# A change to a kernel

A Trainium2 kernel in Tile for eight cores. Each change is traced through the code before it is run; then its result is given, and at the end why.

## The inputs

From the reference program:

~~~python
kernel_name = 'mk_conv_seq_d2_conv_nchw64_dc40f8'
~~~

The reference program's inputs, by name, type and shape, before any split over the cores:

~~~text
x: bfloat16 [4, 64, 80, 80]
L0_conv_mask: bfloat16 [1, 1, 80, 80]
L1_conv_mask: bfloat16 [1, 1, 80, 80]
~~~

## The kernel

This version passes the check below.

~~~python
import numpy as np
import ml_dtypes
import concourse.bass as bass
import concourse.tile as tile
from concourse import mybir
from concourse.libnrt import PhysicalAddress, get_dma_mask_from_physical, logical_to_physical_core_id
from concourse.kernels.custom_comms.operand import DstId, remote_transfer
BF = mybir.dt.bfloat16
F32 = mybir.dt.float32
ACTF = mybir.ActivationFunctionType
ALU = mybir.AluOpType
AX = mybir.AxisListType
ET = mybir.EngineType
PSUM = bass.MemoryType.PSUM
W = 41
M0 = 42
FL = 1888
NT = 13
SC = 10.0
ESC = 1e-4
GRP = [list(range(8))]
CH = [(0, 7), (7, 14)]
SEG = [(0, 6), (6, 11)]
XO = M0 + 42
def input_shard_spec():
    return {"x": ("core_a", None, None, None)}
def _tables():
    offs = [dy * W + dx for dy in (-1, 0, 1) for dx in (-1, 0, 1)]
    band = np.zeros((3, 128, 128), np.float32)
    for k in (-1, 0, 1):
        for m in range(128):
            for d in offs:
                r = m + d - 128 * k
                if 0 <= r < 128:
                    band[k + 1, r, m] = 1.0
    valid = np.zeros((128, 14), np.float32)
    for t in range(14):
        for p in range(128):
            y, x = divmod(128 * t + p, W)
            valid[p, t] = 0.0 if (y < 40 and x < 40) else -30000.0
    flags = np.zeros((8, 128, 1), np.float32)
    flags[3::4] = -30000.0
    return band, valid, flags
def _route(arm, peers, per):
    ps = arm.pa.phys
    base = arm.logical - arm.logical % 8
    taken, res = 0, []
    for r in peers:
        pd = logical_to_physical_core_id(base + r, arm.node_id_4, trn_type="TRN2")
        free = get_dma_mask_from_physical(ps, pd) & ~taken
        mine = [e for e in range(16) if free >> e & 1][:per]
        assert len(mine) == per, (ps, pd, per)
        m = sum(1 << e for e in mine)
        taken |= m
        res.append((PhysicalAddress.from_phys(pd), m))
    return res
def _engines(arm, src, dst):
    base = arm.logical - arm.logical % 8
    a = logical_to_physical_core_id(base + src, arm.node_id_4, trn_type="TRN2")
    b = logical_to_physical_core_id(base + dst, arm.node_id_4, trn_type="TRN2")
    return bin(get_dma_mask_from_physical(a, b)).count("1")
def kernel(tc, ins, outs):
    nc = tc.nc
    x = ins["x"]
    out = outs[0]
    band_np, valid_np, flags_np = _tables()
    d_id = nc.inline_tensor(np.eye(128).astype(ml_dtypes.bfloat16))
    d_cst = nc.inline_tensor(np.concatenate([valid_np, band_np[0], band_np[1], band_np[2]], axis=1).astype(np.float32))
    d_flag = nc.inline_tensor(flags_np.reshape(8 * 128, 1))
    pid = nc.partition_id()
    q = pid % 4
    with tc.tile_pool(name="const", bufs=1) as cp, \
         tc.tile_pool(name="img", bufs=1) as ip, \
         tc.tile_pool(name="small", bufs=2) as sp, \
         tc.tile_pool(name="pg", bufs=3, space=PSUM) as pg, \
         tc.tile_pool(name="po", bufs=1, space=PSUM) as po, \
         tc.tile_pool(name="pm", bufs=2, space=PSUM) as pm, \
         tc.manual_schedule():
        def rows41(ap, r0, n):
            return ap[:, M0 + W * r0: M0 + W * (r0 + n)].rearrange("p (a b) -> p a b", b=W)
        XX = ip.tile([128, 2, 40, 80], BF, name="XX")
        YO = [XX, ip.tile([128, 2, 40, 80], BF, name="XX2")]
        nc.sync.dma_start(XX[0:64, 0, 0:20], x[0, :, 0:40:2, :])
        nc.scalar.dma_start(XX[0:64, 0, 20:40], x[0, :, 40:80:2, :])
        nc.scalar.preload_act_table_set("natural_log_exp_and_others")
        identB = cp.tile([128, 128], BF, name="identB")
        nc.gpsimd.dma_start(identB[:], d_id[:, :])
        C = cp.tile([128, 398], F32, name="C")
        nc.gpsimd.dma_start(C[:], d_cst[:, :])
        flag = cp.tile([128, 1], F32, name="flag")
        nc.gpsimd.dma_start(flag[:], d_flag[bass.ds(pid * 128, 128), :])
        vbias = C[:, 0:14]
        bandF = [C[:, 14 + 128 * k:142 + 128 * k] for k in range(3)]
        PBs = [[ip.tile([128, FL], BF, name=f"PB{b}{v}") for v in range(2)] for b in range(2)]
        FFs = [ip.tile([128, 4, FL], BF, name=f"FF{b}") for b in range(2)]
        bTs = [ip.tile([128, 14, 2, 128], BF, name=f"bT{b}") for b in range(2)]
        def segs(nm):
            return [[ip.tile([128, 14, r1 - r0, 42], BF, name=f"{nm}{b}{k}") for k, (r0, r1) in enumerate(SEG)] for b in range(2)]
        As, Bs, Ds = segs("A"), segs("B"), segs("D")
        Rs = [ip.tile([128, 11, 42], BF, name=f"R{b}") for b in range(2)]
        PLs = [ip.tile([128, 2, 451], BF, name=f"PL{b}") for b in range(2)]
        def zero_pb(e, b, v):
            P_ = PBs[b][v]
            e.memset(P_[:, 0:M0 + W], 0.0)
            e.memset(P_[:, M0 + 40 * W:FL], 0.0)
            c = 40 if v == 1 else 0
            e.memset(rows41(P_[:], 1, 39)[:, :, c:c + 1], 0.0)
        def zero_ff(e, b):
            e.memset(FFs[b][64:128, 0, FL - 1:FL], 0.0)
            e.memset(FFs[b][64:128, 1, FL - 41:FL], 0.0)
        zero_pb(nc.vector, 0, 1)
        zero_ff(nc.vector, 0)
        ones32 = cp.tile([128, 32], BF, name="ones32")
        nc.vector.memset(ones32[:], 1.0)
        o32 = cp.tile([128, 128], BF, name="o32")
        nc.vector.memset(o32[:], 0.125)
        tiny = cp.tile([128, 1], F32, name="tiny")
        nc.vector.memset(tiny[:], 1e-20)
        zero_pb(nc.vector, 1, 1)
        zero_ff(nc.vector, 1)
        zero_pb(nc.gpsimd, 0, 0)
        zero_pb(nc.gpsimd, 1, 0)
        def zero_a(b):
            for k in range(2):
                nc.gpsimd.memset(As[b][k][:, :, :, 0:1], 0.0)
                nc.gpsimd.memset(As[b][k][:, :, :, 41:42], 0.0)
        def zero_n(b):
            nc.gpsimd.memset(Rs[b][:], 0.0)
            for k in range(2):
                nc.gpsimd.memset(Bs[b][k][0:41, 0], 0.0)
                nc.gpsimd.memset(Bs[b][k][:, 13], 0.0)
                nc.gpsimd.memset(Ds[b][k][0:1, 0], 0.0)
                for t0, _ in CH:
                    nc.gpsimd.memset(Ds[b][k][:, t0, 0, 0:1], 0.0)
            nc.gpsimd.memset(PLs[b][:], 0.0)
        def dei(eng, b, v, h, r0, n):
            P_ = PBs[b][v]
            eng(rows41(P_[64 * h:64 * h + 64], r0 + h, n)[:, :, (1 - v):(1 - v) + 40], XX[64 * h:64 * h + 64, b, r0:r0 + n, (1 - v):80:2])
        xs = [None, None]
        Zps = [None, None]
        def PF(b, dqs, early):
            FF, PB, bT = FFs[b], PBs[b], bTs[b]
            f = PB[1][0:64]
            dqs[0].dma_start(FF[64:128, 0, 0:FL - 1], PB[1][0:64, 1:FL])
            dqs[1].dma_start(FF[64:128, 1, 0:FL - W], PB[1][0:64, W:FL])
            dqs[2].dma_start(FF[0:64, 2, bass.ds(q * 410 + XO, 451)], PB[1][0:64, bass.ds(q * 410 + XO, 451)])
            if early:
                nc.gpsimd.tensor_copy(FF[0:64, 1], f)
            else:
                dqs[2].dma_start(FF[0:64, 1], f)
                dqs[2].dma_start(FF[0:64, 3], f)
            C2 = sp.tile([128, 16], F32, name="C2")
            nc.vector.memset(C2[:], 0.0)
            sq = sp.tile([128, 14, 64], F32, name="sq")
            pts = []
            for h in range(2):
                pt = pm.tile([128, 8, 128], BF, name="pt", tag="pm")
                pts.append(pt)
                lo, hi = 7 * h, 7 * h + 7
                for t in range(lo, hi):
                    nc.tensor.transpose(pt[:, t - lo, 0:64], PB[1][0:64, M0 + 128 * t:M0 + 128 * t + 128], identB[0:64, 0:64])
                nc.scalar.activation(sq[:, lo:hi], pt[:, 0:7, 0:64], ACTF.Square)
                if h == 1 and early:
                    nc.vector.tensor_copy(FF[0:64, 0], f)
                yield
            for h in range(2):
                lo, hi = 7 * h, 7 * h + 7
                nc.vector.reduce_sum(C2[:, 1 + lo:1 + hi], sq[:, lo:hi], axis=AX.X)
                nc.scalar.copy(bT[:, lo:hi, 1, 0:64], pts[h][:, 0:7, 0:64])
                yield
            if not early:
                nc.vector.tensor_copy(FF[0:64, 0], f)
            pn = pm.tile([128, 512], F32, name="pn", tag="pm")
            for k in range(3):
                nc.tensor.matmul(pn[:, 0:14], bandF[k], C2[:, k:k + 14], start=(k == 0), stop=(k == 2))
            yield
            n2 = sp.tile([128, 14], F32, name="n2")
            nc.vector.tensor_scalar(n2[:], pn[:, 0:14], ESC * ESC, None, op0=ALU.max)
            y0 = sp.tile([128, 14], F32, name="y0")
            nc.scalar.activation(y0[:], n2[:], ACTF.Ln)
            nc.scalar.activation(y0[:], y0[:], ACTF.Exp, scale=-0.5)
            if early:
                nc.scalar.copy(FF[0:64, 3], f)
            yield
            ta = sp.tile([128, 14], F32, name="ta")
            nc.vector.scalar_tensor_tensor(ta[:], n2[:], -0.5, y0[:], op0=ALU.mult, op1=ALU.mult)
            nc.vector.tensor_tensor(ta[:], ta[:], y0[:], op=ALU.mult)
            nc.vector.scalar_tensor_tensor(y0[:], ta[:], 1.5, y0[:], op0=ALU.add, op1=ALU.mult)
            yield
            xn = sp.tile([128, 14], F32, name="xn")
            nc.vector.tensor_tensor(xn[:], n2[:], y0[:], op=ALU.mult)
            sl = sp.tile([128, 14], F32, name="sl")
            xhl = sp.tile([128, 4, 14], BF, name="xhl")
            nc.vector.tensor_copy(xhl[:, 0], xn[:])
            nc.vector.tensor_copy(xhl[:, 2:4], xn[:].unsqueeze(1).broadcast_to([128, 2, 14]))
            nc.vector.tensor_tensor(xhl[:, 1], xn[:], xhl[:, 0], op=ALU.subtract)
            nc.vector.tensor_scalar(sl[:], y0[:], SC, None, op0=ALU.mult)
            xs[b] = sl
            yield
            xp = pm.tile([56, 1024], BF, name="xp", tag="pm")
            nc.tensor.transpose(xp[:, 0:128], xhl[:].rearrange("p a b -> p (a b)"), identB[:])
            xr = sp.tile([56, 2, 128], BF, name="xr")
            nc.vector.tensor_scalar(xr[:, 1, :], xp[:, 0:128], -1.0, None, op0=ALU.mult)
            nc.vector.tensor_copy(xr[:, 0, :], xp[:, 0:128])
            dqs[3].dma_start(FF[64:67, 3, XO:XO + 1792].rearrange("r (t f) -> r t f", f=128), xr[0:42, 1, :])
            dqs[4].dma_start(FF[64:67, 2, XO:XO + 1792].rearrange("r (t f) -> r t f", f=128), xr[14:56, 0, :])
        def PR(b):
            PB, bT = PBs[b], bTs[b]
            for v in (1, 0):
                p0 = 64 if v else 0
                for h in range(2):
                    pt = pm.tile([128, 8, 128], BF, name="pt", tag="pm")
                    lo, hi = 7 * h, 7 * h + 7
                    for t in range(lo, hi):
                        nc.tensor.transpose(pt[:, t - lo, p0:128], PB[v][p0:128, M0 + 128 * t:M0 + 128 * t + 128], identB[p0:128, p0:128])
                    nc.scalar.copy(bT[:, lo:hi, v, p0:128], pt[:, 0:7, p0:128])
                    yield
        def zsum(b, s_, t0, t1):
            r0, r1 = SEG[s_]
            n = 40 * (r1 - r0)
            for t in range(t0, t1):
                gq = t % 4
                nc.tensor.matmul(Zps[b][32 * gq:32 * gq + 32, 0:n].rearrange("p (a b) -> p a b", b=40), ones32[:], As[b][s_][:, t, :, 1:41], start=(t < 4), stop=(t >= 9), skip_group_check=True)
        def G(b, s_, pre=0):
            FF, A = FFs[b], As[b][s_]
            r0, r1 = SEG[s_]
            nr = r1 - r0
            def mv(i, off, K=128):
                a = FF[0:K, i, bass.ds(q * 410 + (M0 + off + W * r0), W * nr)]
                return a.rearrange("p (a b) -> p a b", b=W)[:, :, 0:40]
            Ps = {}
            def head(t):
                P = pg.tile([128, 512], F32, name="P")
                Pv = P[:, 0:40 * nr].rearrange("p (a b) -> p a b", b=40)
                for i, dy in enumerate((-1, 0, 1)):
                    off = dy * W - 1
                    nc.tensor.matmul(Pv, FF[:, 0, M0 + 128 * t + off:M0 + 128 * t + off + 128], mv(0, off), start=(i == 0), stop=False)
                off = -W + 1
                nc.tensor.matmul(Pv, FF[:, 1, M0 + 128 * t + off:M0 + 128 * t + off + 128], mv(1, off), start=False, stop=False)
                Ps[t] = Pv
            for t in range(pre):
                head(t)
            for t in range(NT):
                if t >= pre:
                    head(t)
                yield
                Pv = Ps.pop(t)
                nc.tensor.matmul(Pv, FF[0:67, 3, XO + 128 * t:XO + 128 * t + 128], mv(2, 42, 67), start=False, stop=True)
                nc.scalar.activation(A[:, t, :, 1:41], Pv, ACTF.Exp, bias=vbias[:, t:t + 1], scale=xs[b][:, t:t + 1])
                if t == 6:
                    Zps[b] = pg.tile([128, 512], F32, name="Zp", tag="z", bufs=1)
                if t in (6, 10):
                    zsum(b, s_, t - 6, t - 2)
                yield
        def N(b, s_, yq, wq, mq=None):
            A, B, D, R = As[b][s_], Bs[b][s_], Ds[b][s_], Rs[b]
            mq = mq or nc.sync
            r0, r1 = SEG[s_]
            nr = r1 - r0
            w = 20 * nr
            zsum(b, s_, 8, 13)
            nc.gpsimd.memset(A[:, 13], 0.0)
            yield
            Zh = sp.tile([128, 2 * w], BF, name=f"Zh{s_}")
            nc.scalar.copy(Zh[:], Zps[b][:, 0:2 * w])
            yield
            ZR = pm.tile([128, 512], F32, name="ZR", tag="pm")
            nc.tensor.matmul(ZR[:, 0:2 * w], o32[:], Zh[:], start=True, stop=True)
            yield
            Lz = sp.tile([128, 2 * w], F32, name=f"Lz{s_}")
            nc.scalar.activation(Lz[:], ZR[:, 0:2 * w], ACTF.Ln, bias=tiny[:])
            m = 2 * w - (40 if r1 == 11 else 0)
            nc.scalar.activation(R[:, r0:r0 + m // 40, 1:41], Lz[:, 0:m].rearrange("p (a b) -> p a b", b=40), ACTF.Exp, scale=-1.0)
            if r1 == 11:
                nc.scalar.activation(R[:, 10, 1:41], Lz[:, m:], ACTF.Exp, scale=-1.0, bias=flag[:])
            yield
            F = 42 * nr
            Af = A[:].rearrange("p t a b -> p (t a b)")
            Bf = B[:].rearrange("p t a b -> p (t a b)")
            Df = D[:].rearrange("p t a b -> p (t a b)")
            A3, B3, D3 = (z[:].rearrange("p t a b -> p t (a b)") for z in (A, B, D))
            Rf = R[:, r0:r1].rearrange("p a b -> p (a b)")
            for (t0, t1) in CH:
                t1 = min(t1, 13)
                nc.vector.tensor_tensor(A3[:, t0:t1], A3[:, t0:t1], Rf.unsqueeze(1).broadcast_to([128, t1 - t0, F]), op=ALU.mult)
                mq.dma_start(Bf[41:128, t0 * F:t1 * F], Af[0:87, t0 * F:t1 * F])
                yq.dma_start(Bf[0:41, (t0 + 1) * F:(t1 + 1) * F], Af[87:128, t0 * F:t1 * F])
                yield
            for (t0, t1) in CH:
                nc.vector.tensor_tensor(A3[:, t0:t1, 42:F], A3[:, t0:t1, 42:F], B3[:, t0:t1, 0:F - 42], op=ALU.add)
                if s_:
                    nc.vector.tensor_tensor(A[:, t0:t1, 0], A[:, t0:t1, 0], Bs[b][s_ - 1][:, t0:t1, SEG[s_ - 1][1] - SEG[s_ - 1][0] - 1], op=ALU.add)
                mq.dma_start(Df[1:128, t0 * F + 1:t1 * F], Af[0:127, t0 * F:t1 * F - 1])
                u1 = min(t1, 13)
                wq.dma_start(Df[0:1, (t0 + 1) * F + 1:(u1 + 1) * F], Af[127:128, t0 * F:u1 * F - 1])
                yield
            for (t0, t1) in CH:
                nc.vector.tensor_tensor(A[:, t0:t1, :, 1:42], A[:, t0:t1, :, 1:42], D[:, t0:t1, :, 1:42], op=ALU.add)
                yield
        def GM(b, s_, O, vs):
            bT, A = bTs[b], As[b][s_]
            r0, r1 = SEG[s_]
            for t in range(14):
                K = 128 if t < 13 else 17
                for v in vs:
                    nc.tensor.matmul(O[v][:, W * r0:W * r1].rearrange("p (a b) -> p a b", b=W), bT[0:K, t, v, :], A[0:K, t, :, 1:42], start=(t == 0), stop=(t == 13))
                yield
        def newO():
            return [po.tile([128, 512], F32, name=f"O{v}") for v in range(2)]
        def pl_copy(O, PL, v, s_, p0, p1, eng):
            c = 1 - v
            r0, r1 = SEG[s_]
            src = O[v][p0:p1, W * r0:W * r1].rearrange("p (a b) -> p a b", b=W)[:, :, c:c + 40]
            dst = PL[p0:p1, v, W * r0:W * r1].rearrange("p (a b) -> p a b", b=W)[:, :, c:c + 40]
            if eng is nc.vector:
                eng.tensor_copy(dst, src)
            else:
                eng.copy(dst, src)
        def EX(b):
            PL, PB = PLs[b], PBs[b]
            O = newO()
            with tc.collective(replica_groups=GRP, shared_outs=[PB[0][:], PB[1][:]], sems=3, stream=("x", b)) as cc:
                def send(k, s_, parts):
                    r0, r1 = SEG[s_]
                    per = 4 // len(parts)
                    for arm in tc.SwitchCoreId([ET.Pool], n=512):
                        rank = arm.logical % 8
                        g, qq = rank // 4, rank % 4
                        rt = _route(arm, [4 * g + i for i in range(4)] * len(parts), per)
                        tr = []
                        for i, (v, h) in enumerate(parts):
                            j0 = max(r0, 1 if (h or qq) else 0)
                            j1 = min(r1, 10 if (qq == 3 and not h) else 11)
                            n = W * (j1 - j0)
                            o = M0 + W * (10 * qq + j0)
                            for pa, m in rt[4 * i:4 * i + 4]:
                                tr.append(remote_transfer(dst_ids=[DstId(rid=pa.rid, pnc=pa.pnc)], dma_engine_mask=m, remote_sem=cc.sems[k].sem, src=PL[64 * h:64 * h + 64, v, W * j0:W * j1], dst=PB[v][64 * h:64 * h + 64, o:o + n]))
                        cc.remote_dma_fused(tr)
                    return 4 * len(parts) * per
                yield
                yield from GM(b, 0, O, (1, 0))
                pl_copy(O, PL, 1, 0, 0, 128, nc.scalar)
                pl_copy(O, PL, 0, 0, 0, 128, nc.vector)
                n0 = send(0, 0, [(1, 0), (1, 1), (0, 0), (0, 1)])
                yield
                yield from GM(b, 1, O, (1,))
                pl_copy(O, PL, 1, 1, 0, 64, nc.scalar)
                n1 = send(1, 1, [(1, 0)])
                yield
                yield from GM(b, 1, O, (0,))
                pl_copy(O, PL, 1, 1, 64, 128, nc.vector)
                pl_copy(O, PL, 0, 1, 0, 128, nc.scalar)
                cc.wait_inc(cc.sems[0], n0, acquire=[PB[v][64 * h:64 * h + 64] for v, h in [(1, 0), (1, 1), (0, 0), (0, 1)]])
                cc.wait_inc(cc.sems[1], n1, acquire=[PB[1][0:64]])
                n2 = send(2, 1, [(1, 1), (0, 0), (0, 1)])
                yield
                cc.wait_inc(cc.sems[2], n2, acquire=[PB[v][64 * h:64 * h + 64] for v, h in [(1, 1), (0, 0), (0, 1)]])
                yield
        def FIN(b):
            O = newO()
            Y = sp.tile([64, 22, 80], BF, name="Y")
            OUT = YO[b][:].rearrange("p b a c -> p (b a c)")
            def ycopy(s_):
                r0, r1 = SEG[s_]
                for v in range(2):
                    for h in range(2):
                        src = O[v][64 * h:64 * h + 64, W * r0:W * r1].rearrange("p (a b) -> p a b", b=W)[:, :, (1 - v):(1 - v) + 40]
                        (nc.scalar.copy if v else nc.vector.tensor_copy)(Y[:, 2 * r0 + (1 - h):2 * r1:2, (1 - v):80:2], src)
            with tc.collective(replica_groups=GRP, shared_outs=[YO[b][:]], sems=2, stream=("f", b)) as cc:
                def send(s_):
                    r0, r1 = SEG[s_]
                    for arm in tc.SwitchCoreId([ET.Pool], n=512):
                        rank = arm.logical % 8
                        g, qq = rank // 4, rank % 4
                        ((pa, m),) = _route(arm, [0], _engines(arm, rank, 0))
                        lo = max(2 * r0, 1 if qq == 0 else 2)
                        hi = min(2 * r1, 21 if qq == 3 else 22)
                        y0 = 20 * qq - 1 + lo
                        cc.remote_dma_fused([remote_transfer(dst_ids=[DstId(rid=pa.rid, pnc=pa.pnc)], dma_engine_mask=m, remote_sem=cc.sems[s_].sem, src=Y[:].rearrange("p a b -> p (a b)")[:, lo * 80:hi * 80], dst=OUT[64 * g:64 * g + 64, y0 * 80:(y0 + hi - lo) * 80])])
                        if rank == 0 and s_ == 1:
                            for k in range(2):
                                cc.wait_inc(cc.sems[k], sum(_engines(arm, r, 0) for r in range(8)), acquire=[YO[b][:]])
                yield
                for s_ in range(2):
                    yield from GM(b, s_, O, (0, 1))
                    ycopy(s_)
                    send(s_)
                    yield
        def store(b, eng):
            for g in range(2):
                eng.dma_start(out[2 * g + b].rearrange("c a e -> c (a e)"), YO[b][64 * g:64 * g + 64].rearrange("p b a c -> p (b a c)"))
        def drain(g):
            for _ in g:
                pass
        def step(g, n=1):
            for _ in range(n):
                if next(g, 0) == 0:
                    return
        def weave(main, plan):
            i = 0
            for _ in main:
                for fn in plan.get(i, ()):
                    fn()
                i += 1
            for k in sorted(plan):
                if k >= i:
                    for fn in plan[k]:
                        fn()
        def adv(g, n=1):
            return lambda: step(g, n)
        nc.sync.dma_start(XX[0:64, 1], x[1, :, 0:80:2, :])
        dei(nc.vector.tensor_copy, 0, 1, 0, 0, 20)
        dei(nc.scalar.copy, 0, 1, 0, 20, 20)
        pf0 = PF(0, [nc.sync] * 5, True)
        pf1 = PF(1, [nc.sync] * 5, True)
        pr0 = PR(0)
        pr1 = PR(1)
        step(pf0, 5)
        dei(nc.vector.tensor_copy, 1, 1, 0, 0, 40)
        drain(pf0)
        nc.sync.dma_start(XX[64:128, 0], x[0, :, 1:80:2, :])
        nc.sync.dma_start(XX[64:128, 1], x[1, :, 1:80:2, :])
        zero_a(0)
        step(pf1, 1)
        zero_a(1)
        zero_n(0)
        zero_n(1)
        p = {1: [adv(pf1)], 3: [adv(pf1)], 4: [adv(pf1)],
             5: [lambda: dei(nc.vector.tensor_copy, 0, 1, 1, 0, 40)],
             6: [adv(pf1), lambda: dei(nc.vector.tensor_copy, 0, 0, 0, 0, 40)],
             8: [adv(pf1)], 10: [adv(pf1)], 12: [adv(pf1), lambda: dei(nc.vector.tensor_copy, 0, 0, 1, 0, 40)],
             14: [adv(pr0)], 17: [adv(pr0)], 18: [lambda: dei(nc.vector.tensor_copy, 1, 1, 1, 0, 40)], 20: [adv(pr0)],
             21: [lambda: dei(nc.vector.tensor_copy, 1, 0, 0, 0, 40)], 23: [adv(pr0)], 24: [lambda: dei(nc.vector.tensor_copy, 1, 0, 1, 0, 40)]}
        weave(G(0, 0), p)
        drain(pf1)
        NSTEP = [3, 4, 6, 7, 9, 12, 25, 28, 42, 45]
        def put(p, base, steps, fn):
            for o in steps:
                p.setdefault(base + o, []).append(fn)
        def stream(segs, p):
            i = 0
            for gen in segs:
                for _ in gen:
                    for fn in p.pop(i, ()):
                        fn()
                    i += 1
            for k in sorted(p):
                for fn in p.pop(k):
                    fn()
        def chain(*gs):
            for g in gs:
                yield from g
        def layer(b0_extra, b1_extra, nxt):
            pass
        S = nc.sync
        P_ = nc.gpsimd
        n00, n01 = N(0, 0, S, P_), N(0, 1, S, P_)
        n10, n11 = N(1, 0, S, P_), N(1, 1, nc.scalar, nc.scalar)
        ex0 = EX(0)
        p = {}
        put(p, 0, NSTEP, adv(n00))
        put(p, 26, NSTEP, adv(n01))
        put(p, 52, NSTEP, adv(n10))
        put(p, 6, [0], adv(pr0))
        put(p, 8, [0], adv(pr0))
        put(p, 14, [0, 4], adv(pr0))
        put(p, 33, [0, 4, 8, 12], adv(pr1))
        put(p, 52, [0], adv(ex0, 16))
        put(p, 3, [0], lambda: nc.gpsimd.memset(YO[1][:], 0.0))
        stream([G(0, 1), G(1, 0), G(1, 1)], {k: v for k, v in p.items() if k < 78})
        drain(n01)
        drain(pr0)
        drain(pr1)
        pf0 = PF(0, [nc.sync, nc.sync, nc.gpsimd, nc.gpsimd, nc.sync], False)
        ex1 = EX(1)
        step(n11, 2)
        step(ex0, 6)
        step(n10)
        step(n11)
        step(ex0, 4)
        step(n11)
        step(ex0, 5)
        step(n11, 2)
        step(ex0, 15)
        step(pf0)
        step(n10)
        step(pf0)
        drain(ex0)
        step(pf0, 2)
        drain(n10)
        step(ex1, 5)
        step(pf0)
        step(ex1, 7)
        step(n11)
        step(pf0)
        step(ex1, 4)
        step(pf0)
        step(n11)
        drain(pf0)
        pf1 = PF(1, [nc.sync, nc.sync, nc.gpsimd, nc.gpsimd, nc.sync], False)
        pr0 = PR(0)
        pr1 = PR(1)
        p = {}
        put(p, 0, [1, 2], adv(n11))
        put(p, 5, [0], adv(ex1, 15))
        put(p, 7, [0], adv(ex1, 17))
        put(p, 12, [0, 1, 2, 3, 5, 8, 10, 12, 14], adv(pf1))
        put(p, 28, [0, 2, 4, 6], adv(pr0))
        n00, n01 = N(0, 0, S, P_), N(0, 1, S, P_)
        n10, n11 = N(1, 0, S, P_), N(1, 1, nc.scalar, P_)
        put(p, 26, NSTEP, adv(n00))
        put(p, 52, NSTEP, adv(n01))
        put(p, 78, NSTEP, adv(n10))
        put(p, 59, [0, 4, 8, 12], adv(pr1))
        f0 = FIN(0)
        put(p, 78, [0], adv(f0, 16))
        stream([G(0, 0, 3), G(0, 1), G(1, 0), G(1, 1)], {k: v for k, v in p.items() if k < 104})
        drain(n01)
        drain(pr1)
        step(n11, 2)
        step(f0, 6)
        step(n10)
        step(n11)
        step(f0, 4)
        step(n11)
        step(f0, 4)
        step(n11, 2)
        drain(f0)
        drain(n10)
        f1 = FIN(1)
        step(n11, 2)
        step(f1, 16)
        drain(n11)
        drain(f1)
        store(0, nc.scalar)
        store(1, nc.sync)
~~~

## The check

Each version is built for the chip and then run in the instruction-level simulator with its race detector on. The run must end, and the outputs must be finite and agree with the reference within bounds. A version can fail by a data race, a semaphore race, a deadlock, NaN or inf, wrong values, a read of memory that it has not written, or a refusal by the build. The simulator fills memory that was never written with NaN and refuses most reads of bytes that still belong to an earlier tile. Tile gives a tile its slot at its first write; tiles of one tag take their slots in the order in which the code first writes them, while other ready work may be reordered; a deadlock over slots is found when the kernel is built. The race detector takes semaphore waits and drains, with what follows from them, as order. Queue order serves between TensorE's matmuls and transposes, except in the row-tile case below; on another engine it does not order a compute instruction's write after an earlier compute instruction's read, whatever the distance. It also counts as data races, when nothing orders them, two engines on one PSUM bank and 32-partition quadrant, reads included; two matmuls from different row tiles of one tiling mode into one bank and quadrant; and two Pool instructions in which different Q7 cores both read or both write the same 16 partitions, the cores being counted from each operand's start partition. A wait on an engine's compute instruction covers its earlier compute instructions. Most reads of SBUF or PSUM bytes last written under another tensor's name are refused, padding included.

## Change 1, to the kernel above

~~~diff
--- before.py
+++ after.py
@@ -20,7 +20,7 @@
 ESC = 1e-4
 GRP = [list(range(8))]
 CH = [(0, 7), (7, 14)]
-SEG = [(0, 6), (6, 11)]
+SEGS = [[(0, 6), (6, 11)], [(0, 7), (7, 11)]]
 XO = M0 + 42
 def input_shard_spec():
     return {"x": ("core_a", None, None, None)}
@@ -78,10 +78,10 @@
          tc.manual_schedule():
         def rows41(ap, r0, n):
             return ap[:, M0 + W * r0: M0 + W * (r0 + n)].rearrange("p (a b) -> p a b", b=W)
-        XX = ip.tile([128, 2, 40, 80], BF, name="XX")
-        YO = [XX, ip.tile([128, 2, 40, 80], BF, name="XX2")]
-        nc.sync.dma_start(XX[0:64, 0, 0:20], x[0, :, 0:40:2, :])
-        nc.scalar.dma_start(XX[0:64, 0, 20:40], x[0, :, 40:80:2, :])
+        XX = ip.tile([128, 80, 80], BF, name="XX")
+        YO = [XX, ip.tile([128, 80, 80], BF, name="XX2")]
+        nc.sync.dma_start(XX[0:64, 0:40], x[0, :, 0:40, :])
+        nc.scalar.dma_start(XX[0:64, 40:80], x[0, :, 40:80, :])
         nc.scalar.preload_act_table_set("natural_log_exp_and_others")
         identB = cp.tile([128, 128], BF, name="identB")
         nc.gpsimd.dma_start(identB[:], d_id[:, :])
@@ -95,8 +95,10 @@
         FFs = [ip.tile([128, 4, FL], BF, name=f"FF{b}") for b in range(2)]
         bTs = [ip.tile([128, 14, 2, 128], BF, name=f"bT{b}") for b in range(2)]
         def segs(nm):
-            return [[ip.tile([128, 14, r1 - r0, 42], BF, name=f"{nm}{b}{k}") for k, (r0, r1) in enumerate(SEG)] for b in range(2)]
+            return [[ip.tile([128, 14, r1 - r0, 42], BF, name=f"{nm}{b}{k}") for k, (r0, r1) in enumerate(SEGS[b])] for b in range(2)]
         As, Bs, Ds = segs("A"), segs("B"), segs("D")
+        E_ = ip.tile([128, 14, SEGS[1][1][1] - SEGS[1][1][0], 42], BF, name="E")
+        EX_ = ip.tile([128, 14, 42], BF, name="EX")
         Rs = [ip.tile([128, 11, 42], BF, name=f"R{b}") for b in range(2)]
         PLs = [ip.tile([128, 2, 451], BF, name=f"PL{b}") for b in range(2)]
         def zero_pb(e, b, v):
@@ -133,9 +135,12 @@
                 for t0, _ in CH:
                     nc.gpsimd.memset(Ds[b][k][:, t0, 0, 0:1], 0.0)
             nc.gpsimd.memset(PLs[b][:], 0.0)
+            if b:
+                nc.gpsimd.memset(E_[:], 0.0)
+                nc.gpsimd.memset(EX_[:], 0.0)
         def dei(eng, b, v, h, r0, n):
             P_ = PBs[b][v]
-            eng(rows41(P_[64 * h:64 * h + 64], r0 + h, n)[:, :, (1 - v):(1 - v) + 40], XX[64 * h:64 * h + 64, b, r0:r0 + n, (1 - v):80:2])
+            eng(rows41(P_[64 * h:64 * h + 64], r0 + h, n)[:, :, (1 - v):(1 - v) + 40], XX[64 * b:64 * b + 64, 2 * r0 + h:2 * (r0 + n):2, (1 - v):80:2])
         xs = [None, None]
         Zps = [None, None]
         def PF(b, dqs, early):
@@ -168,8 +173,6 @@
                 nc.vector.reduce_sum(C2[:, 1 + lo:1 + hi], sq[:, lo:hi], axis=AX.X)
                 nc.scalar.copy(bT[:, lo:hi, 1, 0:64], pts[h][:, 0:7, 0:64])
                 yield
-            if not early:
-                nc.vector.tensor_copy(FF[0:64, 0], f)
             pn = pm.tile([128, 512], F32, name="pn", tag="pm")
             for k in range(3):
                 nc.tensor.matmul(pn[:, 0:14], bandF[k], C2[:, k:k + 14], start=(k == 0), stop=(k == 2))
@@ -181,6 +184,8 @@
             nc.scalar.activation(y0[:], y0[:], ACTF.Exp, scale=-0.5)
             if early:
                 nc.scalar.copy(FF[0:64, 3], f)
+            else:
+                nc.vector.tensor_copy(FF[0:64, 0], f)
             yield
             ta = sp.tile([128, 14], F32, name="ta")
             nc.vector.scalar_tensor_tensor(ta[:], n2[:], -0.5, y0[:], op0=ALU.mult, op1=ALU.mult)
@@ -216,14 +221,14 @@
                     nc.scalar.copy(bT[:, lo:hi, v, p0:128], pt[:, 0:7, p0:128])
                     yield
         def zsum(b, s_, t0, t1):
-            r0, r1 = SEG[s_]
+            r0, r1 = SEGS[b][s_]
             n = 40 * (r1 - r0)
             for t in range(t0, t1):
                 gq = t % 4
                 nc.tensor.matmul(Zps[b][32 * gq:32 * gq + 32, 0:n].rearrange("p (a b) -> p a b", b=40), ones32[:], As[b][s_][:, t, :, 1:41], start=(t < 4), stop=(t >= 9), skip_group_check=True)
         def G(b, s_, pre=0):
             FF, A = FFs[b], As[b][s_]
-            r0, r1 = SEG[s_]
+            r0, r1 = SEGS[b][s_]
             nr = r1 - r0
             def mv(i, off, K=128):
                 a = FF[0:K, i, bass.ds(q * 410 + (M0 + off + W * r0), W * nr)]
@@ -255,7 +260,7 @@
         def N(b, s_, yq, wq, mq=None):
             A, B, D, R = As[b][s_], Bs[b][s_], Ds[b][s_], Rs[b]
             mq = mq or nc.sync
-            r0, r1 = SEG[s_]
+            r0, r1 = SEGS[b][s_]
             nr = r1 - r0
             w = 20 * nr
             zsum(b, s_, 8, 13)
@@ -289,7 +294,7 @@
             for (t0, t1) in CH:
                 nc.vector.tensor_tensor(A3[:, t0:t1, 42:F], A3[:, t0:t1, 42:F], B3[:, t0:t1, 0:F - 42], op=ALU.add)
                 if s_:
-                    nc.vector.tensor_tensor(A[:, t0:t1, 0], A[:, t0:t1, 0], Bs[b][s_ - 1][:, t0:t1, SEG[s_ - 1][1] - SEG[s_ - 1][0] - 1], op=ALU.add)
+                    nc.vector.tensor_tensor(A[:, t0:t1, 0], A[:, t0:t1, 0], Bs[b][s_ - 1][:, t0:t1, SEGS[b][s_ - 1][1] - SEGS[b][s_ - 1][0] - 1], op=ALU.add)
                 mq.dma_start(Df[1:128, t0 * F + 1:t1 * F], Af[0:127, t0 * F:t1 * F - 1])
                 u1 = min(t1, 13)
                 wq.dma_start(Df[0:1, (t0 + 1) * F + 1:(u1 + 1) * F], Af[127:128, t0 * F:u1 * F - 1])
@@ -297,9 +302,54 @@
             for (t0, t1) in CH:
                 nc.vector.tensor_tensor(A[:, t0:t1, :, 1:42], A[:, t0:t1, :, 1:42], D[:, t0:t1, :, 1:42], op=ALU.add)
                 yield
+        def N1(b, s_, yq, wq):
+            A, B, D = As[b][s_], Bs[b][s_], Ds[b][s_]
+            r0, r1 = SEGS[b][s_]
+            F = 42 * (r1 - r0)
+            g = N(b, s_, None, None)
+            for _ in range(3):
+                next(g)
+                yield
+            Bl = Bs[b][s_ - 1]
+            nl = Bl.shape[2] - 1
+            nc.gpsimd.memset(D[:, 13], 0.0)
+            nc.sync.dma_start(EX_[1:128, :, 1:42], Bl[0:127, :, nl, 0:41])
+            nc.sync.dma_start(EX_[0:1, 1:14, 1:42], Bl[127:128, 0:13, nl, 0:41])
+            next(g)
+            yield
+            Af, Bf, Df, Ef = (z[:].rearrange("p t a b -> p (t a b)") for z in (A, B, D, E_))
+            A3 = A[:].rearrange("p t a b -> p t (a b)")
+            Rf = Rs[b][:, r0:r1].rearrange("p a b -> p (a b)")
+            for (t0, t1) in CH:
+                t1 = min(t1, 13)
+                nc.vector.tensor_tensor(A3[:, t0:t1], A3[:, t0:t1], Rf.unsqueeze(1).broadcast_to([128, t1 - t0, F]), op=ALU.mult)
+                nc.sync.dma_start(Bf[41:128, t0 * F:t1 * F], Af[0:87, t0 * F:t1 * F])
+                nc.gpsimd.dma_start(Bf[0:41, (t0 + 1) * F:(t1 + 1) * F], Af[87:128, t0 * F:t1 * F])
+                nc.scalar.dma_start(Ef[42:128, t0 * F + 1:t1 * F], Af[0:86, t0 * F:t1 * F - 1])
+                nc.gpsimd.dma_start(Ef[0:42, (t0 + 1) * F + 1:(t1 + 1) * F], Af[86:128, t0 * F:t1 * F - 1])
+                nc.sync.dma_start(Df[1:128, t0 * F + 1:t1 * F], Af[0:127, t0 * F:t1 * F - 1])
+                nc.scalar.dma_start(Df[0:1, (t0 + 1) * F + 1:(t1 + 1) * F], Af[127:128, t0 * F:t1 * F - 1])
+                yield
+            for (t0, t1) in CH:
+                nc.vector.tensor_tensor(A[:, t0:t1, 0], A[:, t0:t1, 0], Bl[:, t0:t1, nl], op=ALU.add)
+                nc.vector.tensor_tensor(A[:, t0:t1, 1:], A[:, t0:t1, 1:], B[:, t0:t1, 0:r1 - r0 - 1], op=ALU.add)
+                yield
+                nc.vector.tensor_tensor(D[:, t0:t1, 0], D[:, t0:t1, 0], EX_[:, t0:t1], op=ALU.add)
+                nc.vector.tensor_tensor(D[:, t0:t1, 1:], D[:, t0:t1, 1:], E_[:, t0:t1, 0:r1 - r0 - 1], op=ALU.add)
+                yield
+        def GM1(b, s_, O):
+            bT = bTs[b]
+            r0, r1 = SEGS[b][s_]
+            for i, (t0, t1) in enumerate(CH):
+                for k, T in enumerate((As[b][s_], Ds[b][s_])):
+                    for t in range(t0, t1):
+                        K = 128 if t < 13 else 17
+                        for v in (0, 1):
+                            nc.tensor.matmul(O[v][:, W * r0:W * r1].rearrange("p (a b) -> p a b", b=W), bT[0:K, t, v, :], T[0:K, t, :, 1:42], start=(t == 0 and k == 0), stop=(t == 13 and k == 1))
+                    yield
         def GM(b, s_, O, vs):
             bT, A = bTs[b], As[b][s_]
-            r0, r1 = SEG[s_]
+            r0, r1 = SEGS[b][s_]
             for t in range(14):
                 K = 128 if t < 13 else 17
                 for v in vs:
@@ -307,9 +357,9 @@
                 yield
         def newO():
             return [po.tile([128, 512], F32, name=f"O{v}") for v in range(2)]
-        def pl_copy(O, PL, v, s_, p0, p1, eng):
+        def pl_copy(b, O, PL, v, s_, p0, p1, eng):
             c = 1 - v
-            r0, r1 = SEG[s_]
+            r0, r1 = SEGS[b][s_]
             src = O[v][p0:p1, W * r0:W * r1].rearrange("p (a b) -> p a b", b=W)[:, :, c:c + 40]
             dst = PL[p0:p1, v, W * r0:W * r1].rearrange("p (a b) -> p a b", b=W)[:, :, c:c + 40]
             if eng is nc.vector:
@@ -321,7 +371,7 @@
             O = newO()
             with tc.collective(replica_groups=GRP, shared_outs=[PB[0][:], PB[1][:]], sems=3, stream=("x", b)) as cc:
                 def send(k, s_, parts):
-                    r0, r1 = SEG[s_]
+                    r0, r1 = SEGS[b][s_]
                     per = 4 // len(parts)
                     for arm in tc.SwitchCoreId([ET.Pool], n=512):
                         rank = arm.logical % 8
@@ -339,36 +389,36 @@
                     return 4 * len(parts) * per
                 yield
                 yield from GM(b, 0, O, (1, 0))
-                pl_copy(O, PL, 1, 0, 0, 128, nc.scalar)
-                pl_copy(O, PL, 0, 0, 0, 128, nc.vector)
+                pl_copy(b, O, PL, 1, 0, 0, 128, nc.scalar)
+                pl_copy(b, O, PL, 0, 0, 0, 128, nc.vector)
                 n0 = send(0, 0, [(1, 0), (1, 1), (0, 0), (0, 1)])
                 yield
                 yield from GM(b, 1, O, (1,))
-                pl_copy(O, PL, 1, 1, 0, 64, nc.scalar)
+                pl_copy(b, O, PL, 1, 1, 0, 64, nc.scalar)
                 n1 = send(1, 1, [(1, 0)])
                 yield
                 yield from GM(b, 1, O, (0,))
-                pl_copy(O, PL, 1, 1, 64, 128, nc.vector)
-                pl_copy(O, PL, 0, 1, 0, 128, nc.scalar)
+                pl_copy(b, O, PL, 1, 1, 64, 128, nc.vector)
+                pl_copy(b, O, PL, 0, 1, 0, 128, nc.scalar)
                 cc.wait_inc(cc.sems[0], n0, acquire=[PB[v][64 * h:64 * h + 64] for v, h in [(1, 0), (1, 1), (0, 0), (0, 1)]])
                 cc.wait_inc(cc.sems[1], n1, acquire=[PB[1][0:64]])
                 n2 = send(2, 1, [(1, 1), (0, 0), (0, 1)])
                 yield
                 cc.wait_inc(cc.sems[2], n2, acquire=[PB[v][64 * h:64 * h + 64] for v, h in [(1, 1), (0, 0), (0, 1)]])
                 yield
-        def FIN(b):
+        def FIN(b, gm1):
             O = newO()
             Y = sp.tile([64, 22, 80], BF, name="Y")
-            OUT = YO[b][:].rearrange("p b a c -> p (b a c)")
+            OUT = YO[b][:].rearrange("p a c -> p (a c)")
             def ycopy(s_):
-                r0, r1 = SEG[s_]
+                r0, r1 = SEGS[b][s_]
                 for v in range(2):
                     for h in range(2):
                         src = O[v][64 * h:64 * h + 64, W * r0:W * r1].rearrange("p (a b) -> p a b", b=W)[:, :, (1 - v):(1 - v) + 40]
                         (nc.scalar.copy if v else nc.vector.tensor_copy)(Y[:, 2 * r0 + (1 - h):2 * r1:2, (1 - v):80:2], src)
             with tc.collective(replica_groups=GRP, shared_outs=[YO[b][:]], sems=2, stream=("f", b)) as cc:
                 def send(s_):
-                    r0, r1 = SEG[s_]
+                    r0, r1 = SEGS[b][s_]
                     for arm in tc.SwitchCoreId([ET.Pool], n=512):
                         rank = arm.logical % 8
                         g, qq = rank // 4, rank % 4
@@ -377,18 +427,45 @@
                         hi = min(2 * r1, 21 if qq == 3 else 22)
                         y0 = 20 * qq - 1 + lo
                         cc.remote_dma_fused([remote_transfer(dst_ids=[DstId(rid=pa.rid, pnc=pa.pnc)], dma_engine_mask=m, remote_sem=cc.sems[s_].sem, src=Y[:].rearrange("p a b -> p (a b)")[:, lo * 80:hi * 80], dst=OUT[64 * g:64 * g + 64, y0 * 80:(y0 + hi - lo) * 80])])
-                        if rank == 0 and s_ == 1:
-                            for k in range(2):
-                                cc.wait_inc(cc.sems[k], sum(_engines(arm, r, 0) for r in range(8)), acquire=[YO[b][:]])
-                yield
-                for s_ in range(2):
-                    yield from GM(b, s_, O, (0, 1))
-                    ycopy(s_)
-                    send(s_)
+                def wait(s_):
+                    for arm in tc.SwitchCoreId([ET.Pool], n=512):
+                        if arm.logical % 8 == 0:
+                            cc.wait_inc(cc.sems[s_], sum(_engines(arm, r, 0) for r in range(8)), acquire=[YO[b][:]])
+                yield
+                yield from GM(b, 0, O, (0, 1))
+                ycopy(0)
+                send(0)
+                yield
+                if b == 0:
+                    wait(0)
+                    store(b, 0, [nc.gpsimd, nc.gpsimd])
                     yield
-        def store(b, eng):
+                yield from gm1(b, O)
+                ycopy(1)
+                if b == 1:
+                    wait(0)
+                    store(b, 0, [nc.scalar, nc.sync])
+                send(1)
+                yield
+                wait(1)
+                store(b, 1, [nc.sync, nc.scalar])
+                yield
+        def store(b, s_, engs):
+            e = 2 * SEGS[b][0][1]
             for g in range(2):
-                eng.dma_start(out[2 * g + b].rearrange("c a e -> c (a e)"), YO[b][64 * g:64 * g + 64].rearrange("p b a c -> p (b a c)"))
+                src = YO[b][64 * g:64 * g + 64].rearrange("p a c -> p (a c)")
+                dst = out[2 * g + b].rearrange("c a e -> c (a e)")
+                if s_ == 0:
+                    def cut(z):
+                        return z.rearrange("p (q r) -> p q r", q=4)[:, :, 80:(e - 1) * 80]
+                    engs[g].dma_start(cut(dst), cut(src))
+                    engs[g].dma_start(dst[:, 0:80], src[:, 0:80])
+                else:
+                    o = (e - 1) * 80
+                    def cut(z):
+                        return z[:, o:o + 4800].rearrange("p (q r) -> p q r", q=3)[:, :, 0:(22 - e) * 80]
+                    engs[g].dma_start(cut(dst), cut(src))
+                    engs[g].dma_start(dst[:, o + 4800:], src[:, o + 4800:])
         def drain(g):
             for _ in g:
                 pass
@@ -408,31 +485,20 @@
                         fn()
         def adv(g, n=1):
             return lambda: step(g, n)
-        nc.sync.dma_start(XX[0:64, 1], x[1, :, 0:80:2, :])
+        nc.sync.dma_start(XX[64:128], x[1])
         dei(nc.vector.tensor_copy, 0, 1, 0, 0, 20)
-        dei(nc.scalar.copy, 0, 1, 0, 20, 20)
-        pf0 = PF(0, [nc.sync] * 5, True)
-        pf1 = PF(1, [nc.sync] * 5, True)
+        dei(nc.vector.tensor_copy, 0, 1, 0, 20, 20)
+        pf0 = PF(0, [nc.sync, nc.sync, nc.sync, nc.sync, nc.scalar], True)
+        pf1 = PF(1, [nc.sync, nc.sync, nc.gpsimd, nc.sync, nc.sync], False)
         pr0 = PR(0)
         pr1 = PR(1)
         step(pf0, 5)
         dei(nc.vector.tensor_copy, 1, 1, 0, 0, 40)
         drain(pf0)
-        nc.sync.dma_start(XX[64:128, 0], x[0, :, 1:80:2, :])
-        nc.sync.dma_start(XX[64:128, 1], x[1, :, 1:80:2, :])
         zero_a(0)
-        step(pf1, 1)
+        zero_n(0)
         zero_a(1)
-        zero_n(0)
         zero_n(1)
-        p = {1: [adv(pf1)], 3: [adv(pf1)], 4: [adv(pf1)],
-             5: [lambda: dei(nc.vector.tensor_copy, 0, 1, 1, 0, 40)],
-             6: [adv(pf1), lambda: dei(nc.vector.tensor_copy, 0, 0, 0, 0, 40)],
-             8: [adv(pf1)], 10: [adv(pf1)], 12: [adv(pf1), lambda: dei(nc.vector.tensor_copy, 0, 0, 1, 0, 40)],
-             14: [adv(pr0)], 17: [adv(pr0)], 18: [lambda: dei(nc.vector.tensor_copy, 1, 1, 1, 0, 40)], 20: [adv(pr0)],
-             21: [lambda: dei(nc.vector.tensor_copy, 1, 0, 0, 0, 40)], 23: [adv(pr0)], 24: [lambda: dei(nc.vector.tensor_copy, 1, 0, 1, 0, 40)]}
-        weave(G(0, 0), p)
-        drain(pf1)
         NSTEP = [3, 4, 6, 7, 9, 12, 25, 28, 42, 45]
         def put(p, base, steps, fn):
             for o in steps:
@@ -455,31 +521,34 @@
         S = nc.sync
         P_ = nc.gpsimd
         n00, n01 = N(0, 0, S, P_), N(0, 1, S, P_)
-        n10, n11 = N(1, 0, S, P_), N(1, 1, nc.scalar, nc.scalar)
+        n10, n11 = N(1, 0, S, P_), N(1, 1, P_, S)
         ex0 = EX(0)
         p = {}
-        put(p, 0, NSTEP, adv(n00))
-        put(p, 26, NSTEP, adv(n01))
-        put(p, 52, NSTEP, adv(n10))
-        put(p, 6, [0], adv(pr0))
-        put(p, 8, [0], adv(pr0))
-        put(p, 14, [0, 4], adv(pr0))
-        put(p, 33, [0, 4, 8, 12], adv(pr1))
-        put(p, 52, [0], adv(ex0, 16))
-        put(p, 3, [0], lambda: nc.gpsimd.memset(YO[1][:], 0.0))
-        stream([G(0, 1), G(1, 0), G(1, 1)], {k: v for k, v in p.items() if k < 78})
+        put(p, 1, [0], lambda: dei(nc.vector.tensor_copy, 0, 1, 1, 0, 40))
+        put(p, 4, [0], lambda: dei(nc.vector.tensor_copy, 0, 0, 0, 0, 40))
+        put(p, 7, [0], lambda: dei(nc.vector.tensor_copy, 0, 0, 1, 0, 40))
+        for k, (v, h) in enumerate([(1, 1), (0, 0), (0, 1)]):
+            put(p, 12 + k, [0], lambda v=v, h=h: dei(nc.gpsimd.tensor_copy, 1, v, h, 0, 40))
+        put(p, 10, [0, 2, 5, 7, 10, 13, 16, 18, 22], adv(pf1))
+        put(p, 34, [0, 3, 6, 9], adv(pr0))
+        put(p, 56, [0, 4, 8, 12], adv(pr1))
+        put(p, 26, NSTEP, adv(n00))
+        put(p, 52, NSTEP, adv(n01))
+        put(p, 78, NSTEP, adv(n10))
+        put(p, 78, [0], adv(ex0, 16))
+        put(p, 40, [0], lambda: nc.gpsimd.memset(YO[1][:], 0.0))
+        stream([G(0, 0), G(0, 1), G(1, 0), G(1, 1)], {k: v for k, v in p.items() if k < 104})
         drain(n01)
-        drain(pr0)
-        drain(pr1)
-        pf0 = PF(0, [nc.sync, nc.sync, nc.gpsimd, nc.gpsimd, nc.sync], False)
+        pf0 = PF(0, [nc.sync, nc.sync, nc.gpsimd, nc.gpsimd, nc.scalar], False)
         ex1 = EX(1)
         step(n11, 2)
-        step(ex0, 6)
+        step(ex0, 2)
+        step(n11)
+        step(ex0, 3)
         step(n10)
-        step(n11)
         step(ex0, 4)
         step(n11)
-        step(ex0, 5)
+        step(ex0, 6)
         step(n11, 2)
         step(ex0, 15)
         step(pf0)
@@ -488,14 +557,17 @@
         drain(ex0)
         step(pf0, 2)
         drain(n10)
-        step(ex1, 5)
-        step(pf0)
-        step(ex1, 7)
-        step(n11)
         step(pf0)
         step(ex1, 4)
         step(pf0)
         step(n11)
+        step(ex1, 4)
+        step(pf0)
+        step(pf0)
+        step(pf0)
+        step(ex1, 7)
+        step(n11)
+        step(ex1, 1)
         drain(pf0)
         pf1 = PF(1, [nc.sync, nc.sync, nc.gpsimd, nc.gpsimd, nc.sync], False)
         pr0 = PR(0)
@@ -507,30 +579,30 @@
         put(p, 12, [0, 1, 2, 3, 5, 8, 10, 12, 14], adv(pf1))
         put(p, 28, [0, 2, 4, 6], adv(pr0))
         n00, n01 = N(0, 0, S, P_), N(0, 1, S, P_)
-        n10, n11 = N(1, 0, S, P_), N(1, 1, nc.scalar, P_)
+        n10, n11 = N(1, 0, S, P_), N1(1, 1, None, None)
         put(p, 26, NSTEP, adv(n00))
         put(p, 52, NSTEP, adv(n01))
         put(p, 78, NSTEP, adv(n10))
         put(p, 59, [0, 4, 8, 12], adv(pr1))
-        f0 = FIN(0)
+        f0 = FIN(0, lambda b, O: GM(b, 1, O, (0, 1)))
         put(p, 78, [0], adv(f0, 16))
+        put(p, 83, [0], adv(f0))
         stream([G(0, 0, 3), G(0, 1), G(1, 0), G(1, 1)], {k: v for k, v in p.items() if k < 104})
         drain(n01)
         drain(pr1)
         step(n11, 2)
-        step(f0, 6)
+        step(f0, 2)
+        step(n11)
+        step(f0, 3)
         step(n10)
         step(n11)
-        step(f0, 4)
-        step(n11)
-        step(f0, 4)
+        step(f0, 9)
         step(n11, 2)
+        step(f0)
         drain(f0)
         drain(n10)
-        f1 = FIN(1)
-        step(n11, 2)
+        f1 = FIN(1, lambda b, O: GM1(b, 1, O))
+        step(n11, 4)
         step(f1, 16)
         drain(n11)
         drain(f1)
-        store(0, nc.scalar)
-        store(1, nc.sync)
~~~

### Trace

1. Diff in order:
   - `SEGS` gives batch 1 segments of 7 and 4 rows. This alters A/B/D shapes, the Zps/O column ranges and the sp tags `Zh`/`Lz`.
   - `XX`/`XX2` become `[128, 80, 80]`, with batch on partition halves. `dei` reads `XX[64*b:...]`.
   - New tiles `E_` and `EX_` are zeroed in `zero_n(1)`.
   - The non-early FF[0:64,0] copy moves one stage later.
   - `N1`/`GM1` are new (layer 2, batch 1, segment 1).
   - FIN splits its waits, and `store` is split by segment.
   - The schedule changes: pf1 is non-early, Pool runs three `dei` copies, and step counts move.

2. Shapes with seven rows. P and Zps use 280 of 512 columns. O uses 41\*7 = 287, then 287:451. In N for (7,11): w=80 and m=160-40=120, so R rows 7..9 are written, then row 10 with flag. `Zh0` and `Lz0` grow from 240 to 280 columns and each tag takes the larger size. E adds 4704 bytes and EX 1176. The sum stays near 198 KB against about 208 KiB. Closed.

3. Image layout. Previously XX held even rows of both batches below partition 64; now x[0] is on 0:64 and x[1] on 64:128. `dei` for r0=0, h=1, n=40 reads image rows 1,3..79 and writes PB rows 1..40, as before. One SBUF input and a 64-partition shift keep the partition in dim 0. YO flattens to the same 6400 elements. Every byte of XX is DMA-written before the first dei. Closed.

4. Do the Pool `dei` copies conflict by core? All three read XX[64:128] from start 64, so the same core takes the same partitions. (1,0,1) writes PB[1][0][64:128] from start 64, so core 0 takes 64..79. The earlier `zero_pb(nc.gpsimd, 1, 0)` starts at 0, so core 4 wrote 64..79. The bytes meet: row 40 covers 1683..1722 and the memset covers `M0 + 40 * W` = 1682 to 1888. The Trainium skill's GPSIMD page says consecutive Pool instructions are no barrier between cores and a wait on the producer's semaphore is needed. This is a write-after-write on one tile. Tile records such dependencies and generates the semaphores, and no hand-written synchronisation is bypassed here. Whether a self-wait on Pool is emitted is not printed, so some risk remains. The (1,1) copy follows a Vector memset, an ordinary cross-engine wait.

5. pf1 non-early. `dqs[2]` is gpsimd and carries FF[...,2], [1] and [3]. FF[0:64,0] is copied by Vector at the sixth stage. The nine advances land at 10,12,15,17,20,23,26,28,32, and G(1,0) starts at 52. Every FF plane is written before its read.

6. Tag `pm` has two slots. pf1 takes pt at 10 and 12, frees them at 15 and 17, takes pn at 20 (read at 23) and xp at 32. n00 takes ZR at 32 (read at 33). pr0 runs 34..43, each pt copied in its own step. In the tail, n11's ZR (third step) is read at the fourth, with no other pm tile left held across it. In layer 2, pr0 and ZR at 32 need two slots. No cycle.

7. Step counts, layer 1. n11 gets 2+1+1+2+1+1 = 8, then two at 1 and 2, making N's ten stages, before `adv(ex1, 15)` at 5. ex1 gets 4+4+7+1 = 16, which reaches the first send, after `drain(n10)`. ex0 gets 16 at 78, with n00 done at 71, then 2+3+4+6 = 15 to send 1 after `drain(n01)`. `drain(ex0)` precedes ex1's first step, so O0/O1 (bufs=1) are not held twice.

8. Does `N1` compute the same sum? N forms A[p,a,c] + B[p,a-1,c], then adds that at (p-1, c-1). B[p] is A[p-41], so the last term is A[p-42,a-1,c-1]. `Ef[42:128, ...+1]` takes Af[0:86], and `Ef[0:42]` of t+1 takes Af[86:128]. D takes the one-partition shift of bare A. Row 0 uses Bl row `nl` = 6, and EX is Bl at p-1 and c-1. D\[..,a\] += E\[..,a-1\] gives the fourth term, and GM1 adds A and D in PSUM. Columns 0 and 41 of A are zeroed by R before the shifts.

9. Is everything N1 reads initialised? Chunks stop at 13, so D[1:128,13] would keep layer-1 data. `nc.gpsimd.memset(D[:, 13], 0.0)` clears it, and the partition-0 DMA then refills row 0. E's untouched bytes are zero from `zero_n`. EX[0,0] and its column 0 are zero. Bl is final at n10's sixth stage, index 90, before N1's fourth. `g` stops at N's fourth yield, so its `None` queue is never used.

10. In-place adds follow both multiplications and their outgoing DMAs. A is overwritten after the DMAs read it, a tracked tile dependency. Vector operands all start at partition 0, so the quadrant hazard on the skill's VectorE page does not arise.

11. GM1 starts at t=0,k=0 and stops at t=13,k=1. Its `start` clears written bits in a bank where seg 0's columns sit complete. The PSUM page says bits clear and data stays, so seg 0 is safe. N1's ten stages are emitted (2+1+1+2+4) before GM1.

12. Store rows. For b=0, e=12: seg 0 sends row 0 and 20qq+1..20qq+10, and the cut takes rows 1..10 of each 20. For b=1, e=14: rows 1..12. Seg 1 sends 20qq+e-1..20qq+20, the last up to 79. The cut takes 22-e rows from e-1, three groups, then the tail from 60+e-1. All 80 rows appear once, so a seg-0 store reads no byte still arriving under semaphore 1.

13. Can the early wait hang? `wait(0)` at 83 blocks only rank 0's Pool. Every rank has issued send 0 at 78, and within f0 peers wait for nothing from rank 0 after it. Each semaphore has one waiter and the full engine count. f0: 16+1+14+1 and a drain, before f1 opens.

14. Sums, schedule, initialisation and stores close. The riskiest access is Pool's write of PB[1][0] row 40 over the memset by other cores. The line creating the tracked dependency is `dei(nc.gpsimd.tensor_copy, 1, v, h, 0, 40)` on the same tile, ordered by Tile's own semaphores. The forecast is a pass, with a Pool core race as the main alternative.

Verdict before the run: it passes the check (chance of passing: 69 in 100).

### Result

The version read memory that it had not written, or went out of bounds.

~~~text
concourse.bass_interp.WorkerFailure: Worker process crashed during simulation: 2 (exit code 1), 3 (exit code 1), 4 (exit code 1), 6 (exit code 1), 7 (exit code 1), 8 (exit code 1)
Worker 2 raised RuntimeError: Attempt to read data for sbuf tensor D11_154 (id: 30) accessed memory that's partially uninitialized
(The other workers' errors are in this exception's `raised`, and on stderr.)
~~~

## Trying a fix

The message names `D11`, which is `Ds[1][1]`, on worker 2; the other workers' errors are not shown. With `F` = 42 * 4 = 168, the partition-0 transfers fill `Df[0:1, (t0 + 1) * F + 1:...]`: 169 to 1343, then 1345 to 2351. `zero_n` clears partition 0 of tile 0 and the first element of tile 7. Elements 168 and 1344, column 0 of row 0 in tiles 1 and 8, are written in neither layer. `N` adds only columns 1:42 and `GM1` multiplies only those. The new line `D[:, t0:t1, 0]` in `N1` adds all 42 columns, so it reads one such element per chunk. The repair here is to keep column 0 out. Slicing this add suffices: rows from 1 on are fully written, and `E_`, `EX_`, A and B have their whole planes filled.

~~~diff
--- before.py
+++ after.py
@@ -335,5 +335,5 @@
                 nc.vector.tensor_tensor(A[:, t0:t1, 1:], A[:, t0:t1, 1:], B[:, t0:t1, 0:r1 - r0 - 1], op=ALU.add)
                 yield
-                nc.vector.tensor_tensor(D[:, t0:t1, 0], D[:, t0:t1, 0], EX_[:, t0:t1], op=ALU.add)
+                nc.vector.tensor_tensor(D[:, t0:t1, 0, 1:42], D[:, t0:t1, 0, 1:42], EX_[:, t0:t1, 1:42], op=ALU.add)
                 nc.vector.tensor_tensor(D[:, t0:t1, 1:], D[:, t0:t1, 1:], E_[:, t0:t1, 0:r1 - r0 - 1], op=ALU.add)
                 yield
~~~

The add now touches exactly the columns that `GM1` uses, all of which the memsets and transfers have written, and no used sum changes. No tile, wait or space is added. The risk lies in what the crash hid: the split stores beside segment-1 arrivals. The split stores have not been shown to pass the race detector, so a second fault remains possible. Chance of passing: 77 in 100.

The patched version passed the check.

The run confirms that the first-row add held the only uninitialised read in D11 that the check saw. It also clears the risks in the forecast, the Pool copies and the split stores, in the simulator; the patched version was not run on a chip. The patch cures the fault, because nothing reads the two unwritten elements any more. It adds no order and gives up no overlap and no part of the change. Clearing those two elements would be another place to mend.

## Why change 1 failed

The rule that decides the case, that bytes never written may as a rule not be read, is the checker's. Before the change the gap was harmless, since `N`, the only reader of D, read only columns `1:42`.

On a chip (not run) the add is elementwise, the stray value stays in column 0, and `GM1` reads `1:42`: only the checker objects.

The trace in hindsight. Step 9 went wrong. It asked "Is everything N1 reads initialised?" and answered for D only at t = 13 and in the row 0 that the partition-0 DMA "refills". Column 0 was checked for A (in step 8) and for EX, but not for D. Step 14 repeats the error in saying that initialisation closes. Setting `Df[0:1, (t0 + 1) * F + 1:(t1 + 1) * F]` against `Ds[b][k][:, t0, 0, 0:1]` would have shown that the memset and the DMA start in different tiles.

Step 13 is also loose in saying that `wait(0)` blocks rank 0's Pool: `cc.wait_inc` by default executes nothing and makes later accesses of the acquired buffer wait, here the store on `nc.gpsimd` right behind it.

The Pool core overlap named in steps 4 and 14 stands unchanged in the patched version, which ran clean, so it was ordered there. The counts in steps 5, 6, 7, 11 and 12 hold.

To carry over. When new code widens a read of a tile filled by shifted DMAs to whole rows, list the elements each DMA's `+ 1` start skips on every partition range, and match each against a memset or another transfer that writes that same element.
